# Modulation prologue computed feature-major: transposed adaLN products, one gathered store of the four late modulation rows, and the waits rearranged around them

A Trainium2 kernel in raw Bass, reviewed for correctness before it was run.

## The reference

~~~python
import numpy as np
import jax
import jax.numpy as jnp
def _softmax(x, axis=-1):
    return jax.nn.softmax(x, axis=axis)
def _gelu(x):
    return jax.nn.gelu(x, approximate=True)
def _silu(x):
    return jax.nn.silu(x)
def _sigmoid(x):
    return jax.nn.sigmoid(x)
def _layernorm(x, axis=-1, eps=1e-05):
    m = jnp.mean(x, axis=axis, keepdims=True)
    v = jnp.var(x, axis=axis, keepdims=True)
    return (x - m) / jnp.sqrt(v + eps)
def _scatter_add(tgt, idx, src, axis=0):
    return tgt.at[idx].add(src)
def _segment_sum(src, seg, n):
    return jax.ops.segment_sum(src, seg, n)
kernel_name = 'mk_adaln_d1_jaxref_r8_a32c88'
def setup_inputs(seed: int=0):
    np.random.seed(seed)
    _w = jnp.asarray
    def _L0_attn_setup():
        import jax, jax.numpy as jnp
        import numpy as np
        HIDDEN = 512
        N_HEADS = 32
        KV_HEADS = 8
        HEAD_DIM = 128
        LOW_RANK = 64
        TOP_K_ROPE = 32
        ROPE_THETA = 10000.0
        B, S = (2, 256)
        GROUPS = N_HEADS // KV_HEADS
        _half = HEAD_DIM // 2
        _m = np.ones(_half, dtype=bool)
        _m[:TOP_K_ROPE] = False
        _m = np.concatenate([_m, _m])
        NOPE_MASK = np.tile(_m, KV_HEADS)
        ROPE_IDX = jnp.asarray(np.where(~NOPE_MASK)[0])
        NOPE_IDX = jnp.asarray(np.where(NOPE_MASK)[0])
        R_DIM = int((~NOPE_MASK).sum())
        C_DIM = LOW_RANK * KV_HEADS
        def _rope_tables(seq_len, dtype):
            inv_freq = 1.0 / ROPE_THETA ** (np.arange(0, HEAD_DIM, 2, dtype=np.float32) / HEAD_DIM)
            pos = np.arange(seq_len, dtype=np.float32)
            freqs = np.outer(pos, inv_freq)
            emb = np.concatenate([freqs, freqs], axis=-1)
            return (jnp.asarray(np.cos(emb), dtype), jnp.asarray(np.sin(emb), dtype))
        def _rotate_half(x):
            x1, x2 = (x[..., :HEAD_DIM // 2], x[..., HEAD_DIM // 2:])
            return jnp.concatenate([-x2, x1], axis=-1)
        key = jax.random.key(seed)
        ks = jax.random.split(key, 7)
        s = 0.02
        return {'hidden_states': jax.random.normal(ks[0], (B, S, HIDDEN), jnp.float32), 'Wq': jax.random.normal(ks[1], (N_HEADS * HEAD_DIM, HIDDEN), jnp.float32) * s, 'Wkr': jax.random.normal(ks[2], (R_DIM, HIDDEN), jnp.float32) * s, 'Wdk': jax.random.normal(ks[3], (C_DIM, HIDDEN), jnp.float32) * s, 'Wupk': jax.random.normal(ks[4], (KV_HEADS * HEAD_DIM - R_DIM, C_DIM), jnp.float32) * s, 'Wupv': jax.random.normal(ks[5], (KV_HEADS * HEAD_DIM, C_DIM), jnp.float32) * s, 'Wo': jax.random.normal(ks[6], (HIDDEN, N_HEADS * HEAD_DIM), jnp.float32) * s}
    _L0_attn_in = _L0_attn_setup()
    def _L0_ffn_setup():
        import jax, jax.numpy as jnp
        import numpy as np
        K_TOP = 8
        key = jax.random.key(seed)
        k1, k2, k3 = jax.random.split(key, 3)
        B, S, H, E = (4, 512, 512, 64)
        hidden_states = jax.random.normal(k1, (B, S, H), dtype=jnp.float32)
        router_weight = jax.random.normal(k2, (E, H), dtype=jnp.float32)
        router_bias = jnp.zeros((E,), dtype=jnp.float32)
        expert_bias = jax.random.normal(k3, (E, H), dtype=jnp.float32) * 0.1
        return {'hidden_states': hidden_states, 'router_weight': router_weight, 'router_bias': router_bias, 'expert_bias': expert_bias}
    _L0_ffn_in = _L0_ffn_setup()
    _L0_c = _w((lambda *s: np.random.randn(*s).astype(np.float32) * 0.05)(4, 512))
    _L0_wmod = _w((lambda *s: np.random.randn(*s).astype(np.float32) * 0.05)(512, 6 * 512) * 512 ** (-0.5))
    _d = {'L0_attn_hidden_states': _L0_attn_in['hidden_states'], 'L0_attn_Wq': _L0_attn_in['Wq'], 'L0_attn_Wkr': _L0_attn_in['Wkr'], 'L0_attn_Wdk': _L0_attn_in['Wdk'], 'L0_attn_Wupk': _L0_attn_in['Wupk'], 'L0_attn_Wupv': _L0_attn_in['Wupv'], 'L0_attn_Wo': _L0_attn_in['Wo'], 'L0_ffn_router_weight': _L0_ffn_in['router_weight'], 'L0_ffn_router_bias': _L0_ffn_in['router_bias'], 'L0_ffn_expert_bias': _L0_ffn_in['expert_bias'], 'L0_c': _L0_c, 'L0_wmod': _L0_wmod}
    _x0 = _d['L0_attn_hidden_states']
    _d['L0_attn_hidden_states'] = jax.random.normal(jax.random.fold_in(jax.random.key(seed), 1), (4, 512, 512), dtype=_x0.dtype)
    del _x0
    return _d
def reference(L0_attn_hidden_states, L0_attn_Wq, L0_attn_Wkr, L0_attn_Wdk, L0_attn_Wupk, L0_attn_Wupv, L0_attn_Wo, L0_ffn_router_weight, L0_ffn_router_bias, L0_ffn_expert_bias, L0_c, L0_wmod):
    def _L0_attn_ref(hidden_states, Wq, Wkr, Wdk, Wupk, Wupv, Wo):
        import jax, jax.numpy as jnp
        import numpy as np
        HIDDEN = 512
        N_HEADS = 32
        KV_HEADS = 8
        HEAD_DIM = 128
        LOW_RANK = 64
        TOP_K_ROPE = 32
        ROPE_THETA = 10000.0
        B, S = (2, 256)
        GROUPS = N_HEADS // KV_HEADS
        _half = HEAD_DIM // 2
        _m = np.ones(_half, dtype=bool)
        _m[:TOP_K_ROPE] = False
        _m = np.concatenate([_m, _m])
        NOPE_MASK = np.tile(_m, KV_HEADS)
        ROPE_IDX = jnp.asarray(np.where(~NOPE_MASK)[0])
        NOPE_IDX = jnp.asarray(np.where(NOPE_MASK)[0])
        R_DIM = int((~NOPE_MASK).sum())
        C_DIM = LOW_RANK * KV_HEADS
        def _rope_tables(seq_len, dtype):
            inv_freq = 1.0 / ROPE_THETA ** (np.arange(0, HEAD_DIM, 2, dtype=np.float32) / HEAD_DIM)
            pos = np.arange(seq_len, dtype=np.float32)
            freqs = np.outer(pos, inv_freq)
            emb = np.concatenate([freqs, freqs], axis=-1)
            return (jnp.asarray(np.cos(emb), dtype), jnp.asarray(np.sin(emb), dtype))
        def _rotate_half(x):
            x1, x2 = (x[..., :HEAD_DIM // 2], x[..., HEAD_DIM // 2:])
            return jnp.concatenate([-x2, x1], axis=-1)
        bsz, q_len, _ = hidden_states.shape
        dt = hidden_states.dtype
        q = (hidden_states @ Wq.T).reshape(bsz, q_len, N_HEADS, HEAD_DIM).transpose(0, 2, 1, 3)
        k_r0 = hidden_states @ Wkr.T
        key_flat = jnp.zeros((bsz, q_len, KV_HEADS * HEAD_DIM), dt).at[..., ROPE_IDX].set(k_r0)
        k = key_flat.reshape(bsz, q_len, KV_HEADS, HEAD_DIM).transpose(0, 2, 1, 3)
        cos, sin = _rope_tables(q_len, dt)
        cos, sin = (cos[None, None], sin[None, None])
        q = q * cos + _rotate_half(q) * sin
        k = k * cos + _rotate_half(k) * sin
        k_r = k.transpose(0, 2, 1, 3).reshape(bsz, q_len, KV_HEADS * HEAD_DIM)[..., ROPE_IDX]
        c_kv = hidden_states @ Wdk.T
        k_c = c_kv @ Wupk.T
        v = (c_kv @ Wupv.T).reshape(bsz, q_len, KV_HEADS, HEAD_DIM).transpose(0, 2, 1, 3)
        key_full = jnp.zeros((bsz, q_len, KV_HEADS * HEAD_DIM), dt).at[..., NOPE_IDX].set(k_c).at[..., ROPE_IDX].set(k_r)
        k = key_full.reshape(bsz, q_len, KV_HEADS, HEAD_DIM).transpose(0, 2, 1, 3)
        k = jnp.repeat(k, GROUPS, axis=1)
        v = jnp.repeat(v, GROUPS, axis=1)
        scale = 1.0 / jnp.sqrt(jnp.asarray(HEAD_DIM, dt))
        scores = jnp.einsum('bhqd,bhkd->bhqk', q, k) * scale
        causal = jnp.tril(jnp.ones((q_len, q_len), bool))
        scores = jnp.where(causal[None, None], scores, jnp.asarray(-1000000000.0, dt))
        attn = jax.nn.softmax(scores, axis=-1)
        out = jnp.einsum('bhqk,bhkd->bhqd', attn, v)
        out = out.transpose(0, 2, 1, 3).reshape(bsz, q_len, N_HEADS * HEAD_DIM)
        return out @ Wo.T
    def _L0_ffn_ref(hidden_states, router_weight, router_bias, expert_bias):
        import jax, jax.numpy as jnp
        import numpy as np
        K_TOP = 8
        B, S, H = hidden_states.shape
        E = router_weight.shape[0]
        T = B * S
        flat = hidden_states.reshape(T, H)
        logits = jnp.einsum('th,eh->te', flat, router_weight) + router_bias
        scores = jax.nn.softmax(logits, axis=-1)
        topk_w, topk_idx = jax.lax.top_k(scores, K_TOP)
        w_sum = topk_w.sum(axis=-1, keepdims=True)
        w_dense = jnp.zeros((T, E), dtype=scores.dtype).at[jnp.arange(T)[:, None], topk_idx].add(topk_w)
        bias_mix = jnp.einsum('te,eh->th', w_dense, expert_bias)
        out = flat * w_sum + bias_mix
        return out.reshape(B, S, H)
    x = L0_attn_hidden_states
    mod = (_silu(L0_c) @ L0_wmod).reshape(L0_c.shape[0], 6, 1, -1)
    sa, ca, ga, sb, cb, gb = (mod[:, 0], mod[:, 1], mod[:, 2], mod[:, 3], mod[:, 4], mod[:, 5])
    ga = (2 * (ga >= 0) - 1) * jnp.maximum(jnp.abs(ga), 0.25)
    gb = (2 * (gb >= 0) - 1) * jnp.maximum(jnp.abs(gb), 0.25)
    h = _layernorm(x, axis=-1) * (1 + ca) + sa
    x = x + ga * _L0_attn_ref(h, L0_attn_Wq, L0_attn_Wkr, L0_attn_Wdk, L0_attn_Wupk, L0_attn_Wupv, L0_attn_Wo)
    h = _layernorm(x, axis=-1) * (1 + cb) + sb
    x = x + gb * _L0_ffn_ref(h, L0_ffn_router_weight, L0_ffn_router_bias, L0_ffn_expert_bias)
    return x
_drawn_inputs = setup_inputs
def setup_inputs(seed=0):
    import zlib
    import numpy as np
    out = dict(_drawn_inputs(seed))
    spreads = {'L0_ffn_router_bias': (0.0, 2.0)}
    factors = {'L0_attn_Wq': 8.0,
     'L0_attn_Wkr': 8.0,
     'L0_attn_Wdk': 7.543,
     'L0_attn_Wupk': 8.0,
     'L0_attn_Wupv': 7.451,
     'L0_attn_Wo': 7.397,
     'L0_ffn_router_weight': 60.347,
     'L0_ffn_expert_bias': 59.908}
    for name, (base, spread) in spreads.items():
        noise = np.random.default_rng([zlib.crc32(name.encode()), seed]).standard_normal(out[name].shape)
        drawn = base * np.exp(spread * noise) if base else spread * noise
        out[name] = jnp.asarray(drawn.astype(out[name].dtype))
    for name, factor in factors.items():
        out[name] = (out[name] * factor).astype(out[name].dtype)
    return out
~~~

## The kernel before

This version passed the check below.

Parts that the change does not touch are left out, as marked.

~~~python
from contextlib import ExitStack
import numpy as np
import concourse.bass as bass
from concourse import mybir
F32 = mybir.dt.float32
F32R = mybir.dt.float32r
ALU = mybir.AluOpType
ACT = mybir.ActivationFunctionType
P = 128
BATCH, SEQ, HID = 4, 512, 512
HEADS, KV, HD = 32, 8, 128
GROUP = HEADS // KV
LOW = 64
ROPE_HALF = 32
EXPERTS = 64
CH = HID // P
QT = SEQ // P
TILES = BATCH * QT
STEPS = BATCH * GROUP
NOPE = HD - 2 * ROPE_HALF
KVC = NOPE + HD
CAUSAL = P * QT * (QT + 1) // 2
SCALE = 1.0 / float(np.sqrt(np.float32(HD)))
EPS = 1e-5
MASKED = -1e30
LOWEST = -3e38
CHUNKS = ["wo0", "wo1", "wo2", "wo3", "wk", "wq0", "wv", "wq1", "wq2", "wq3"]
CHUNK_STEP = {1: [0, 1], 2: [2], 3: [3], 10: [4, 5], 11: [6], 12: [7], 13: [8], 14: [9]}
HALVES = [(3, 2), (1, 0)]
FIRST_CHUNKS = CHUNKS[4:]
def q_offset(qt):
    return P * qt * (qt + 1) // 2
KEY_ORDER = [0, 1, 3, 2]
KEY_OFFSET = {0: 0, 1: 512, 3: 896, 2: 1024}
class Mark:
    def __init__(self, ctx, nc, name, per=1, stride=STEPS, start=0):
        self.sem, self.per, self.stride, self.start = ctx.enter_context(nc.semaphore(name)), per, stride, start
    def up(self, instruction):
        instruction.then_inc(self.sem, 1)
    def wait(self, engine, t, n=None):
        g, k = t
        n = self.per if n is None else n
        constant = self.start + self.per * k + n
        if isinstance(g, int):
            value = self.per * self.stride * g + constant
            if value > 0:
                engine.wait_ge(self.sem, value)
        else:
            assert constant > 0
            engine.wait_ge(self.sem, g * (self.per * self.stride) + constant)
class Count:
    def __init__(self, ctx, nc, name):
        self.sem, self.value = ctx.enter_context(nc.semaphore(name)), 0
    def up(self, instruction, by=1):
        instruction.then_inc(self.sem, by)
        self.value += by
        return self.value
    def wait(self, engine, value=None):
        engine.wait_ge(self.sem, self.value if value is None else value)
def build(nc, A, out):
    pe, act, dve, pool, sp = nc.tensor, nc.scalar, nc.vector, nc.gpsimd, nc.sync
    ctx = ExitStack()
    with ctx:
        def mark(name, per=1, stride=STEPS, start=0):
            return Mark(ctx, nc, name, per, stride, start)
        def count(name):
            return Count(ctx, nc, name)
        F_RING, W_RING = 5, 4
        base = (nc.sbuf_base + 63) // 64 * 64
        class Region:
            def __init__(self, start):
                self.at = start
            def take(self, name, shape, dt=F32):
                t = nc.alloc_sbuf_tensor_at(name, shape, dt, offset=self.at)
                self.at += (4 * int(np.prod(shape[1:])) + 31) // 32 * 32
                return t
        whole = Region(base)
        ident = whole.take("ident", [P, P])
        cos_t = whole.take("cos_t", [P, SEQ])
        sin_t = whole.take("sin_t", [P, SEQ])
        mask = whole.take("mask", [P, SEQ])
        y = whole.take("y", [P, TILES, HID])
        modT = whole.take("modT", [P, 2, CH, BATCH])
        stage = [whole.take(f"stage{i}", [P, HID]) for i in range(2)]
        hi_start = whole.at
        lo_start = hi_start + 4 * BATCH * CH * SEQ
        hT = [whole.take(f"hT_{p}", [P, BATCH * CH, SEQ], F32R) for p in ("hi", "lo")]
        wq = [whole.take(f"wq_{p}", [P, GROUP, CH, HD], F32R) for p in ("hi", "lo")]
        wk = [whole.take(f"wk_{p}", [P, CH, HD], F32R) for p in ("hi", "lo")]
        wv = [whole.take(f"wv_{p}", [P, CH, HD], F32R) for p in ("hi", "lo")]
        wo_at = whole.at
        wo = [whole.take(f"wo_{p}", [P, GROUP, HID], F32R) for p in ("hi", "lo")]
        shared = whole.at
        OT = [whole.take(f"OT_{p}", [P, GROUP, SEQ], F32R) for p in ("hi", "lo")]
        PT = [whole.take(f"PT_{p}", [P, CAUSAL], F32R) for p in ("hi", "lo")]
        probs_at = [whole.at + 4 * CAUSAL * i for i in range(3)]
        probs = [whole.take(f"probs{i}", [P, CAUSAL]) for i in range(2)]
        qT1_at = whole.at + 2 * 4 * SEQ
        qT = [[whole.take(f"qT_{p}{i}", [P, SEQ], F32R) for p in ("hi", "lo")] for i in range(2)]
        kT = [whole.take(f"kT_{p}", [P, SEQ], F32R) for p in ("hi", "lo")]
        v = [whole.take(f"v_{p}", [P, QT, HD], F32R) for p in ("hi", "lo")]
        kv_raw = whole.take("kv_raw", [P, SEQ])
        wait_slot = whole.take("wait_slot", [P, QT])
        kv_rot = whole.take("kv_rot", [P, SEQ])
        rot_c = whole.take("rot_c", [P, SEQ])
        rot_s = whole.take("rot_s", [P, SEQ])
        row_max, neg_max, row_sum, row_inv = (
            [whole.take(f"{n}{i}", [P, QT]) for i in range(2)] for n in ("row_max", "neg_max", "row_sum", "row_inv"))
        router_bias = whole.take("router_bias", [P, EXPERTS])
        small = [whole.take(f"small{i}", [P, 9]) for i in range(F_RING)]
        top8 = [whole.take(f"top8_{i}", [P, 8]) for i in range(F_RING)]
        bn6 = [whole.take(f"bn6_{i}", [P, 6]) for i in range(F_RING)]
        minus_half = whole.take("minus_half", [P, 1])
        assert whole.at <= nc.sbuf_usable_end
        hT_bytes = 4 * CH * SEQ
        after0 = Region(lo_start)
        experts = after0.take("experts", [EXPERTS, HID])
        router = after0.take("router", [P, CH, EXPERTS])
        logit, rest, weight = ([after0.take(f"{n}{i}", [P, EXPERTS]) for i in range(W_RING)]
                               for n in ("logit", "rest", "weight"))
        weightT = [after0.take(f"weightT{i}", [EXPERTS, P]) for i in range(W_RING)]
        assert after0.at <= lo_start + hT_bytes
        after1 = Region(lo_start + hT_bytes)
        after2 = Region(lo_start + 2 * hT_bytes)
        h2 = [(after1 if i < F_RING - 1 else after2).take(f"h2_{i}", [P, HID]) for i in range(F_RING)]
        gate1, shift2, scale2, gate2 = [], [], [], []
        for b in range(BATCH):
            under = Region(hi_start + b * hT_bytes)
            for tiles, n in ((gate1, "gate1"), (shift2, "shift2"), (scale2, "scale2"), (gate2, "gate2")):
                tiles.append(under.take(f"{n}_{b}", [P, HID]))
        x_in, h2T = stage[0], stage[1]
        under_OT = Region(shared)
        wdk = under_OT.take("wdk", [P, CH, HID])
        wup = [under_OT.take(f"wup{i}", [P, CH, 2 * KVC]) for i in range(2)]
        wc_out = [under_OT.take(f"wc_out{i}", [P, 2 * KVC]) for i in range(4)]
        assert under_OT.at <= probs_at[0]
        under_probs0 = Region(probs_at[0])
        modrow = under_probs0.take("modrow", [BATCH, 2, HID])
        assert under_probs0.at <= probs_at[1]
        under_probs1 = Region(probs_at[1])
        h_raw = [under_probs1.take(f"h_raw{i}", [P, SEQ]) for i in range(2)]
        c_in = under_probs1.take("c_in", [P, CH, BATCH])
        c_exp = under_probs1.take("c_exp", [P, CH, BATCH])
        c_silu = under_probs1.take("c_silu", [P, CH, BATCH])
        stats = under_probs1.take("stats", [P, QT, 6])
        mean_var = under_probs1.take("mean_var", [P, TILES, 2])
        ve = under_probs1.take("ve", [P, TILES])
        rstd = under_probs1.take("rstd", [P, TILES])
        power = under_probs1.take("power", [P, TILES])
        assert under_probs1.at <= probs_at[2]
        under_qT1 = Region(qT1_at)
        gate_a = under_qT1.take("gate_a", [BATCH, HID])
        gate_b = under_qT1.take("gate_b", [BATCH, HID])
        wmod = []
        for j, at in enumerate((hi_start + 2 * hT_bytes, lo_start + 2 * hT_bytes,
                                hi_start + 3 * hT_bytes, lo_start + 3 * hT_bytes, wo_at, wo_at + 4 * GROUP * HID)):
            wmod.append(Region(at).take(f"wmod{j}", [P, CH, HID]))
        bank = {n: ctx.enter_context(nc.psum_tensor(f"bank_{n}", [P, 512], F32))
                for n in ("ta", "tb", "s3", "s2", "s1", "q", "pv", "x")}
        wc_d = nc.dram_tensor("wc_scratch", [KV, P, CH, KVC], F32).ap()
        mod_d = nc.dram_tensor("mod_scratch", [4, BATCH, HID], F32).ap()
        d_ident = count("d_ident")
        d_const, d_c, d_wdk = count("d_const"), count("d_c"), count("d_wdk")
        d_x = [count(f"d_x{b}") for b in range(BATCH)]
        d_wmod = [count(f"d_wmod{j}") for j in range(6)]
        d_wup = [count(f"d_wup{i}") for i in range(2)]
        d_wc = [count(f"d_wc{i}") for i in range(4)]
        d_mod = [count(f"d_mod{i}") for i in range(2)]
        pe_mod, pe_comb, pe_xt, pe_modT = count("pe_mod"), count("pe_comb"), count("pe_xt"), count("pe_modT")
        act_pro, act_comb, act_h = count("act_pro"), count("act_comb"), count("act_h")
        dve_pro, dve_mod, dve_ln, dve_xn, dve_h = (count("dve_pro"), count("dve_mod"), count("dve_ln"),
                                                   count("dve_xn"), count("dve_h"))
        pool_ln, pool_h = count("pool_ln"), count("pool_h")
        x_tiles = A["x"].rearrange("(b j p) n -> b p j n", p=P, j=QT)
        wmod_v = A["wmod"].rearrange("(c p) (j n) -> j p c n", p=P, n=HID)
        def load_wmod(j):
            d_wmod[j].up(sp.dma_start(wmod[j][:], wmod_v[j]), 16)
        def load_wup(n):
            if n >= 2:
                pe_comb.wait(sp, CH * (n - 1))
            d_wup[n % 2].up(sp.dma_start(wup[n % 2][:], A["wup"][n]), 16)
        def load_x(b):
            d_x[b].up(sp.dma_start(y[:, QT * b:QT * b + QT, :], x_tiles[b]), 16)
        d_c.up(act.dma_start(c_in[:], A["c"]), 16)
# ... lines 185 to 187 left out
        load_wmod(0)
        d_ident.up(act.dma_start(ident[:], A["ident"]), 16)
        load_wmod(1)
        load_x(1)
        load_wup(1)
        d_c.wait(act)
        act_pro.up(act.activation(c_exp[:], c_in[:], ACT.Exp, scale=-1.0))
        act_pro.wait(dve)
        n = dve_pro.up(dve.tensor_scalar(c_exp[:], c_exp[:], 1.0, None, ALU.add))
        dve_pro.wait(dve, n)
        n = dve_pro.up(dve.reciprocal(c_exp[:], c_exp[:]))
        dve_pro.wait(dve, n)
        silu_ready = dve_pro.up(dve.tensor_tensor(c_silu[:], c_in[:], c_exp[:], ALU.mult))
        dve_pro.up(dve.memset(power[:], -0.5))
        power_ready = dve_pro.value
        def modulation(j):
            ps = bank["ta" if j % 2 == 0 else "tb"]
            dve_pro.wait(pe, silu_ready)
            d_wmod[j].wait(pe, 16)
            if j >= 2:
                dve_mod.wait(pe, mod_read[j - 2])
            for c in range(CH):
                mm = pe.matmul(ps[0:BATCH, :], c_silu[:, c, :], wmod[j][:, c, :], start=(c == 0), stop=(c == CH - 1))
            pe_mod.up(mm)
            pe_mod.wait(dve, j + 1)
            where = modrow[:, j % 2, :]
            if j in (2, 3):
                pe_modT.wait(dve, 1)
            if j >= 4:
                dve.wait_ge(d_mod[j % 2].sem, 16)
            if j in (0, 3):
                mod_read.append(dve_mod.up(dve.tensor_copy(where, ps[0:BATCH, :])))
            elif j in (1, 4):
                mod_read.append(dve_mod.up(dve.tensor_scalar(where, ps[0:BATCH, :], 1.0, None, ALU.add)))
            else:
                if j == 5:
                    dve_mod.wait(dve, gate_read[0])
                dve_mod.up(dve.tensor_scalar(gate_a[:], ps[0:BATCH, :], 0.0, 2.0, ALU.is_ge, ALU.mult))
                dve_mod.wait(dve)
                mod_read.append(dve_mod.up(dve.scalar_tensor_tensor(
                    out=gate_b[:], in0=gate_a[:], scalar=-1.0, in1=ps[0:BATCH, :], op0=ALU.add, op1=ALU.mult)))
                dve_mod.wait(dve)
                dve_mod.up(dve.tensor_scalar(gate_b[:], gate_b[:], 0.25, None, ALU.max))
                dve_mod.wait(dve)
                gate_read.append(dve_mod.up(dve.scalar_tensor_tensor(
                    out=where, in0=gate_a[:], scalar=-1.0, in1=gate_b[:], op0=ALU.add, op1=ALU.mult)))
            mod_done.append(dve_mod.value)
        def store_modulation(j):
            act.wait_ge(dve_mod.sem, mod_done[j])
            d_mod[j % 2].up(act.dma_start(mod_d[j - 2], modrow[:, j % 2, :]), 16)
        mod_read, mod_done, gate_read = [], [], []
        def transpose_modulation():
            dve_mod.wait(pe)
            d_ident.wait(pe)
            for j in range(2):
                for c in range(CH):
                    o = (j * CH + c) * BATCH
                    mm = pe.transpose(bank["q"][:, o:o + BATCH], modrow[:, j, c * P:(c + 1) * P],
                                      ident[0:BATCH, 0:BATCH])
            pe_modT.up(mm)
            pe_modT.wait(dve)
            modT_ready.append(dve_pro.up(dve.tensor_copy(modT[:].rearrange("p j c b -> p (j c b)"),
                                                         bank["q"][:, 0:2 * CH * BATCH])))
        modT_ready = []
        def layer_norm(b):
            d_x[b].wait(dve, 16)
            for j in range(QT):
                m = dve.bn_stats(stats[:, j, :], y[:, QT * b + j, :])
            dve_ln.up(m)
            dve_ln.wait(dve)
            for j in range(QT):
                m = dve.bn_aggr(mean_var[:, QT * b + j, :], stats[:, j, :])
            dve_ln.up(m)
            dve_ln.wait(pool)
            dve_pro.wait(pool, power_ready)
            s = slice(QT * b, QT * b + QT)
            n = pool_ln.up(pool.tensor_scalar(ve[:, s], mean_var[:, s, 1], EPS, None, ALU.add))
            pool_ln.wait(pool, n)
            n = pool_ln.up(pool.tensor_tensor(rstd[:, s], ve[:, s], power[:, s], ALU.pow))
            pool_ln.wait(dve, n)
            for j in range(QT):
                i = QT * b + j
                m = dve.tensor_scalar(y[:, i, :], y[:, i, :], mean_var[:, i, 0:1], rstd[:, i:i + 1],
                                      ALU.subtract, ALU.mult)
            dve_xn.up(m)
        def transpose_h(n):
            b, c = n // CH, n % CH
            ps = bank["s1" if n % 2 == 0 else "pv"]
            dve_xn.wait(pe, b + 1)
            if n >= 2:
                dve_h.wait(pe, n - 1)
            for j in range(QT):
                mm = pe.transpose(ps[:, j * P:(j + 1) * P], y[:, QT * b + j, c * P:(c + 1) * P], ident[:])
            pe_xt.up(mm)
            pe_xt.wait(dve, n + 1)
            if n == 0:
                dve_pro.wait(dve, modT_ready[0])
            if n >= 2:
                pool_h.wait(dve, n - 1)
            dve_h.up(dve.tensor_scalar(h_raw[n % 2][:], ps[:], modT[:, 1, c, b:b + 1], modT[:, 0, c, b:b + 1],
                                       ALU.mult, ALU.add))
            dve_h.wait(act, n + 1)
            if c == 0 and b >= 2:
                pe_mod.wait(act, 2 * (b - 1))
            act_h.up(act.activation(hT[0][:, n, :], h_raw[n % 2][:], ACT.Copy))
            act_h.wait(pool, n + 1)
            pool_h.up(pool.tensor_tensor(hT[1][:, n, :], h_raw[n % 2][:], hT[0][:, n, :].bitcast(F32),
                                         ALU.subtract))
            if c == CH - 1:
                pe_xt.wait(pool, n + 1)
                m = pool.memset(y[:, QT * b:QT * b + QT, :], 0.0)
                if b == BATCH - 1:
                    dve_y.up(m)
        def combine(i):
# ... lines 302 to 305 left out
            if c == 0:
                pe.wait_ge(d_wup[n % 2].sem, 16 * (n // 2 + 1))
            if i >= 2:
                act_comb.wait(pe, i - 1)
            for m in range(CH):
                mm = pe.matmul(ps[:, 0:2 * KVC], wdk[:, m, c * P:(c + 1) * P], wup[n % 2][:, m, :],
                               start=(m == 0), stop=(m == CH - 1))
            pe_comb.up(mm)
            pe_comb.wait(act, i + 1)
            if i >= 4:
                act.wait_ge(d_wc[i % 4].sem, 16 * (i // 4))
            act_comb.up(act.activation(wc_out[i % 4][:], ps[:, 0:2 * KVC], ACT.Copy))
            act_comb.wait(act, i + 1)
            d_wc[i % 4].up(act.dma_start(wc_d[2 * n:2 * n + 2, :, c, :].rearrange("g p k -> p g k"),
                                         wc_out[i % 4][:].rearrange("p (g k) -> p g k", g=2)), 16)
        COMBINED = KV // 2 * CH
        COMBINE_BANKS = ["s3", "s2"] * (COMBINED // 2 - 1) + ["ta", "tb"]
        act_w = mark("act_w", 1, len(CHUNKS))
        pool_w = mark("pool_w", 1, len(CHUNKS))
        d_w = [ctx.enter_context(nc.semaphore(f"d_w{i}")) for i in range(2)]
        parts = [2 if c == "wk" else 1 for c in CHUNKS]
        FIRST = len(FIRST_CHUNKS)
        def chunk_event(i):
# ... lines 329 to 336 left out
        def chunk_load(g, name, slot, free):
# ... lines 338 to 345 left out
            elif name == "wv":
                src = wc_rows[bass.ts(g, P), :].rearrange("p (c k) -> p c k", c=CH)[:, :, NOPE:KVC]
                sp.dma_start(to[:].rearrange("p (c k) -> p c k", c=CH), src).then_inc(d_w[slot], 16)
            else:
                cols = to[:].rearrange("p (a k) -> p a k", k=2 * ROPE_HALF)
                rope = A["wkr"][bass.ts(g, P), :].rearrange("p (a k) -> p a k", k=ROPE_HALF)
                sp.dma_start(cols[:, :, 0:ROPE_HALF], rope).then_inc(d_w[slot], 16)
                nope = wc_rows[bass.ts(g, P), :].rearrange("p (c k) -> p c k", c=CH)[:, :, 0:NOPE]
                for_c = to[:].rearrange("p (c a k) -> p c a k", c=CH, a=2)[:, :, :, ROPE_HALF:2 * ROPE_HALF]
                sp.dma_start(for_c, nope.rearrange("p c (a k) -> p c a k", a=2)).then_inc(d_w[slot], 16)
        wc_rows = wc_d.rearrange("g p c k -> (g p) (c k)")
        def chunk_target(name):
            n = int(name[2]) if name[-1].isdigit() else 0
            flat = {"wo": lambda w: wo[w][:, n, :],
                    "wq": lambda w: wq[w][:, n].rearrange("p c d -> p (c d)"),
# ... lines 361 to 363 left out
        def chunk_split(name, slot, landed, event, free):
            hi, lo = chunk_target(name)
            act.wait_ge(d_w[slot], landed)
            free()
            act_w.up(act.activation(hi, stage[slot][:], ACT.Copy))
            act_w.wait(pool, event)
            pool_w.up(pool.tensor_tensor(lo, stage[slot][:], hi.bitcast(F32), ALU.subtract))
# ... lines 371 to 406 left out
        def q_proj(t):
# ... lines 408 to 410 left out
            if b == 0:
                i = CHUNKS.index(f"wq{h}")
                shift = 0 if k < STEPS else 1
                pool_w.wait(pe, (g, len(CHUNKS) * (shift - 1) + chunk_event(i)), 1)
            for c in range(CH):
                for n, (w, x) in enumerate(passes(wq, hT)):
                    mm = pe.matmul(bank["q"][:], w[:, h, c, :], x[:, b * CH + c, :],
                                   start=(c == 0 and n == 0), stop=(c == CH - 1 and n == 2))
            pe_qp.up(mm)
        def q_rope(t):
            pe_qp.wait(dve, t)
            pool_q.wait(dve, before(t))
            dve.tensor_tensor(rot_c[:], bank["q"][:], cos_t[:], ALU.mult)
            dve.tensor_tensor(rot_s[0:64, :], bank["q"][64:128, :], sin_t[64:128, :], ALU.mult)
            dve_r.up(dve.tensor_tensor(rot_s[64:128, :], bank["q"][0:64, :], sin_t[0:64, :], ALU.mult))
            dve_r.wait(pool, t)
            pool_a.up(pool.tensor_tensor(rot_c[:], rot_c[:], rot_s[:], ALU.add))
        def q_split(t):
            hi, lo = qT[t[1] % 2]
            pool_a.wait(act, t)
            pe_s.wait(act, before(t, 2))
            act_q.up(act.activation(hi[:], rot_c[:], ACT.Copy))
            act_q.wait(pool, t)
            pool_q.up(pool.tensor_tensor(lo[:], rot_c[:], hi[:].bitcast(F32), ALU.subtract))
        def project(u, weights, chunk):
            g, b = u
            if b % BATCH == 0:
                shift = 0 if b < BATCH else 1
                pool_w.wait(pe, (g, len(CHUNKS) * (shift - 1) + chunk_event(CHUNKS.index(chunk))), 1)
            for c in range(CH):
                for n, (w, x) in enumerate(passes(weights, hT)):
                    mm = pe.matmul(bank["x"][:], w[:, c, :], x[:, (b % BATCH) * CH + c, :],
                                   start=(c == 0 and n == 0), stop=(c == CH - 1 and n == 2))
            return mm
        def k_proj(u):
            dve_y.wait(pe, before(u, 2))
# ... lines 447 to 450 left out
        def v_raw(u):
            pe_v.wait(act, u)
            act_k.wait(act, u)
            pool_k.wait(act, u)
            act_vraw.up(act.activation(kv_raw[:], bank["x"][:], ACT.Copy))
        def k_rope(u):
            ps = bank["x"]
# ... lines 458 to 488 left out
        QUERY_ORDER = [3, 2, 1, 0]
        def scores(t, middle=lambda: None):
            pool_q.wait(pe, t)
            if t[1] % GROUP == 0:
# ... lines 493 to 503 left out
        def mask_and_max(t, half):
            m = t[1] % 2
            for qt in HALVES[half]:
                if qt:
                    pe_s.wait(dve, t, 4 if qt == 1 else 4 - qt)
                    dve.memset(wait_slot[:, qt:qt + 1], 0.0)
                ins = dve.tensor_tensor_reduce(row(t, qt), score_bank[qt], mask[:, SEQ - (qt + 1) * P:], 1.0, LOWEST,
# ... lines 511 to 533 left out
        T_PARTS = [("ta", [0]), ("tb", [1, 3]), ("ta", [2])]
# ... lines 535 to 609 left out
        class Tiles:
            def __init__(self, name):
                self.sem = ctx.enter_context(nc.semaphore(name))
            def up(self, instruction):
                instruction.then_inc(self.sem, 1)
            def wait(self, engine, i):
                if i >= 0:
                    engine.wait_ge(self.sem, min(i, TILES - 1) + 1)
        (gated, x1, stat, aggregated, with_eps, root, normed, scaled, shifted, transposed, h2T_copy, logits_done,
         bias, minus_max, exp_done, top_done, replaced, chosen, weighed, wT, wT_copy, mix_done, mixed, gated2,
# ... lines 620 to 681 left out
        def ffn_norm(i, with_pool=True):
# ... lines 683 to 685 left out
            if i in (0, F_RING - 1):
                pe_qp.wait(dve, (KV - 1, (2 if i == 0 else 3) * GROUP - 1))
            if i >= F_RING:
                d_out[m].wait(dve, 16 * (i // F_RING))
# ... lines 690 to 756 left out
        def ffn_weights_T(i, ps):
            weighed.wait(pe, i)
            wT.up(pe.transpose(bank[ps][0:EXPERTS, 0:P], weight[i % W_RING][:], ident[:]))
        @real
        def ffn_weights_copy(i, ps):
            wT.wait(act, i)
            mix_done.wait(act, i - W_RING)
            wT_copy.up(act.activation(weightT[i % W_RING][:], bank[ps][0:EXPERTS, 0:P], ACT.Copy))
        @real
        def ffn_mix(i, ps):
# ... lines 767 to 769 left out
        def ffn_out(i, ps, by=pool):
# ... lines 771 to 773 left out
            mixed.up(dve.scalar_tensor_tensor(out=h2[m][:], in0=h2[m][:], scalar=small[m][:, 8:9],
                                              in1=bank[ps][:], op0=ALU.mult, op1=ALU.add))
            if by is pool:
                mixed.wait(pool, i)
                gated2.up(pool.tensor_tensor(h2[m][:], h2[m][:], gate2[b][:], ALU.mult))
                gated2.wait(pool, i)
                out_done.up(pool.tensor_tensor(h2[m][:], h2[m][:], y[:, i, :], ALU.add))
                out_done.wait(sp, i)
            else:
                mixed.wait(dve, i)
                dve_end.up(dve.tensor_tensor(h2[m][:], h2[m][:], gate2[b][:], ALU.mult))
                dve_end.wait(dve)
                dve_end.up(dve.tensor_tensor(h2[m][:], h2[m][:], y[:, i, :], ALU.add))
                dve_end.wait(sp)
            d_out[m].up(sp.dma_start(out_rows[i], h2[m][:]), 16)
        def step(g, k, last=False, first=False):
# ... lines 790 to 795 left out
            has2 = not last or k + 2 < STEPS
            n = k - GROUP - 1 if last and k > GROUP else None
            transpose_part(t, 0)
            transpose_part(t, 1)
            if has1:
                if n is not None:
                    bias.wait(pe, n - 3)
                    wT_copy.wait(pe, n - 4)
                    mixed.wait(pe, n - 5)
                scores(nxt1, middle=lambda: transpose_part(t, 2))
            else:
                transpose_part(t, 2)
            if has3:
                if n is not None:
                    h2T_copy.wait(pe, n - 2)
                q_proj(nxt3)
# ... lines 812 to 817 left out
            if more and h == 3:
                v_transpose(un)
            if n is not None:
                dve_s.wait(pe, nxt1 if has1 else t)
                ffn_logits(n - 2, "s2")
                ffn_weights_T(n - 3, "s1")
                ffn_mix(n - 4, "s3")
            values(t)
            if n is not None:
                dve_r.wait(pe, nxt3 if has3 else final)
                h2T_copy.wait(pe, n - 2)
                ffn_transpose(n - 1, "q")
            split_part(t, 0)
            split_part(t, 1)
            if n is not None:
                ffn_exp(n - 3)
                ffn_h2T(n - 2, "q")
# ... lines 835 to 854 left out
            if more and h == 2:
                k_split(un)
            if n is not None:
                ffn_top(n - 3)
                ffn_norm(n - 1)
# ... lines 860 to 869 left out
            if h == 0 and not first:
                add_out(before(u))
            if n is not None:
                ffn_bias(n - 2, "s2")
                ffn_weights_copy(n - 3, "s1")
                ffn_out(n - 4, "s3")
            if n is not None:
                ffn_x1(n)
                ffn_stats(n)
# ... lines 879 to 881 left out
        def split_chunks(g, k, last):
            for i in CHUNK_STEP.get(k, []):
# ... lines 884 to 886 left out
                def free(name=name):
# ... lines 888 to 891 left out
                    elif name == "wk":
                        pe_k.wait(act, (g, BATCH - 1))
                    else:
                        pe_qp.wait(act, (g, STEPS - GROUP + int(name[2])))
                chunk_split(name, i % 2, dma_value(g, i), (g, chunk_event(i)), free)
        def group_loads(g, last=False):
            for i, name in enumerate(CHUNKS):
                if last and i >= 4:
                    break
                def stage_free(i=i):
                    pool_w.wait(sp, (g, chunk_event(i) - 2), 1)
                chunk_load(g if i < 4 else g + 1, name, i % 2, stage_free)
        zero = (0, 0)
        rot_clear = dve_pro.up(dve.memset(kv_rot[:], 0.0))
        half_ready = dve_pro.up(dve.memset(minus_half[:], -0.5))
        def split_first(i):
            chunk_split(FIRST_CHUNKS[i], i % 2, first_dma_value(i), (0, i), lambda: None)
        def load_first(i):
            def stage_free():
                if i >= 2:
                    pool_w.wait(sp, (0, i - 2), 1)
                if FIRST_CHUNKS[i] in ("wk", "wv"):
                    for w in d_wc:
                        w.wait(sp, 16)
            chunk_load(0, FIRST_CHUNKS[i], i % 2, stage_free)
        def key_start():
            pool_h.wait(pe, CH)
            k_proj(zero)
            dve_pro.wait(dve, rot_clear)
            d_const.wait(dve, 48)
            k_rope(zero)
        def key_end():
            k_nope(zero)
            k_split(zero)
        def query(n):
            if n == 0:
                dve_pro.wait(pe, modT_ready[0])
            q_proj((0, n))
            q_rope((0, n))
        def query_end(n):
            if n == 1:
                dve_mod.wait(act, mod_done[5])
            q_split((0, n))
        def first_scores():
            dve_h.wait(pe, BATCH * CH - 1)
            act_comb.wait(pe, COMBINED - 2)
            scores(zero)
            for w in d_mod:
                w.wait(dve, 32)
            for half in (0, 1):
                mask_and_max(zero, half)
                exponentials(zero, half)
            for half in (0, 1):
                invert_sums(zero, half)
                normalise(zero, half)
        def combine_late(i):
            for j in (4, 5):
                dve_mod.wait(pe, mod_read[j])
            combine(i)
        C, M, H, W = combine, modulation, transpose_h, split_first
        for stage_, *args in (
                (layer_norm, 0), (C, 0), (C, 1), (C, 2), (C, 3), (M, 0), (M, 1), (transpose_modulation,),
                (H, 0), (H, 1), (layer_norm, 1), (C, 4), (H, 2), (H, 3), (W, 0),
                (C, 5), (H, 4), (C, 6), (H, 5), (W, 1), (C, 7), (H, 6), (H, 7),
                (key_start,), (M, 2), (layer_norm, 2), (key_end,), (W, 2), (C, 8), (C, 9), (store_modulation, 2),
                (H, 8), (v_proj, zero), (v_raw, zero), (H, 9), (M, 3), (W, 3), (v_transpose, zero), (query, 0),
                (store_modulation, 3), (H, 10), (layer_norm, 3), (C, 10), (query_end, 0), (H, 11), (M, 4), (W, 4),
                (C, 11), (H, 12), (store_modulation, 4), (M, 5), (query, 1), (C, 12), (H, 13), (store_modulation, 5),
                (query_end, 1), (C, 13), (H, 14), (W, 5), (H, 15), (first_scores,), (query, 2), (combine_late, 14),
                (query_end, 2), (combine_late, 15)):
            stage_(*args)
        load_first(0)
        load_first(1)
        load_wmod(2)
        for dst, name in ((cos_t, "cos"), (sin_t, "sin"), (mask, "mask")):
            d_const.up(sp.dma_start(dst[:], A[name]), 16)
        load_x(2)
        load_wmod(3)
        load_first(2)
        load_wup(2)
        load_x(3)
        load_first(3)
        load_wmod(4)
# ... lines 975 to 982 left out
        pool_h.wait(dve)
        pe_mod.wait(act)
        for w in d_wc:
            w.wait(act)
            w.wait(sp)
        dve_pro.wait(pool, half_ready)
        dve_y.wait(dve, (0, -1))
        step(0, 0, first=True)
# ... lines 991 to 1032 left out
        ffn_logits(c, "s2")
        ffn_transpose(d, "ta")
        ffn_top(b)
        ffn_h2T(d, "ta")
        ffn_bias(c, "s2")
        wT_copy.wait(pe, a)
        ffn_weights_T(b, "s1")
        ffn_logits(d, "tb")
        ffn_exp(c)
        ffn_weights_copy(b, "s1")
        ffn_out(a, "s3")
        ffn_bias(d, "tb")
        ffn_mix(b, "pv")
        ffn_top(c)
# ... lines 1047 to 1054 left out
        ffn_out(c, "q", dve)
        ffn_mix(d, "ta")
        ffn_out(d, "ta", dve)
        for w in d_out:
            w.wait(sp)
def kernel(L0_attn_hidden_states, L0_attn_Wq, L0_attn_Wkr, L0_attn_Wdk, L0_attn_Wupk, L0_attn_Wupv, L0_attn_Wo,
           L0_ffn_router_weight, L0_ffn_router_bias, L0_ffn_expert_bias, L0_c, L0_wmod):
    import concourse.bacc as bacc
    from concourse.bass_utils import run_bass_kernel_spmd
    def lay(a, shape=None):
        a = np.ascontiguousarray(a)
        return a if shape is None else a.reshape(shape)
    upk = np.asarray(L0_attn_Wupk).reshape(KV, NOPE, HID)
    upv = np.asarray(L0_attn_Wupv).reshape(KV, HD, HID)
    up = np.concatenate([upk, upv], axis=1).reshape(KV // 2, 2 * KVC, CH, P).transpose(0, 3, 2, 1)
    inv_freq = 1.0 / 10000.0 ** (np.arange(0, HD, 2, dtype=np.float32) / HD)
    freqs = np.outer(np.arange(SEQ, dtype=np.float32), inv_freq)
    emb = np.concatenate([freqs, freqs], axis=-1)
    sign = np.concatenate([np.ones(HD // 2, np.float32), -np.ones(HD // 2, np.float32)])[:, None]
    causal = np.zeros((P, SEQ), np.float32)
    causal[:, SEQ - P:] = np.where(np.tril(np.ones((P, P), bool)), 0.0, MASKED)
    arrays = {
        "x": lay(L0_attn_hidden_states, (BATCH * SEQ, HID)),
        "c": lay(np.asarray(L0_c).T.reshape(CH, P, BATCH).transpose(1, 0, 2)),
        "wmod": lay(L0_wmod),
        "wq": lay(np.asarray(L0_attn_Wq).reshape(HEADS, HD, CH, P).transpose(0, 3, 2, 1), (HEADS * P, HID)),
        "wkr": lay(np.asarray(L0_attn_Wkr).reshape(KV, 2 * ROPE_HALF, CH, P).transpose(0, 3, 2, 1),
                   (KV * P, CH * 2 * ROPE_HALF)),
# ... lines 1083 to 1090 left out
        "mask": causal,
        "ident": np.eye(P, dtype=np.float32),
    }
    nc = bacc.Bacc("TRN2", target_bir_lowering=False, num_devices=1)
    aps = {n: nc.dram_tensor(f"in_{n}", a.shape, F32, kind="ExternalInput").ap() for n, a in arrays.items()}
    out = nc.dram_tensor("out_y", (BATCH * SEQ, HID), F32, kind="ExternalOutput").ap()
    build(nc, aps, out)
    r = run_bass_kernel_spmd(nc, [{f"in_{n}": a for n, a in arrays.items()}], core_ids=[0])
    return r.results[0]["out_y"].reshape(BATCH, SEQ, HID)
~~~

## The change

The six modulation products are now computed with the weight block as the stationary operand, so each result lands with features on partitions and only 16 columns wide. The first two go straight from PSUM into `modT`, which removes the row staging and the eight small transposes through bank `q`. The four late ones gather in `late`, are transposed once through bank `ta`, and leave in a single DMA to `mod_d`. The gate scratch moves from under `qT[1]` to under `probs[0]`, and several waits go away with the old stages.

~~~diff
--- before.py
+++ after.py
@@ -65,8 +65,9 @@
             return Mark(ctx, nc, name, per, stride, start)
         def count(name):
             return Count(ctx, nc, name)
         F_RING, W_RING = 5, 4
+        LATE = 4
         base = (nc.sbuf_base + 63) // 64 * 64
         class Region:
             def __init__(self, start):
                 self.at = start
@@ -94,9 +95,8 @@
         OT = [whole.take(f"OT_{p}", [P, GROUP, SEQ], F32R) for p in ("hi", "lo")]
         PT = [whole.take(f"PT_{p}", [P, CAUSAL], F32R) for p in ("hi", "lo")]
         probs_at = [whole.at + 4 * CAUSAL * i for i in range(3)]
         probs = [whole.take(f"probs{i}", [P, CAUSAL]) for i in range(2)]
-        qT1_at = whole.at + 2 * 4 * SEQ
         qT = [[whole.take(f"qT_{p}{i}", [P, SEQ], F32R) for p in ("hi", "lo")] for i in range(2)]
         kT = [whole.take(f"kT_{p}", [P, SEQ], F32R) for p in ("hi", "lo")]
         v = [whole.take(f"v_{p}", [P, QT, HD], F32R) for p in ("hi", "lo")]
         kv_raw = whole.take("kv_raw", [P, SEQ])
@@ -134,9 +134,12 @@
         wup = [under_OT.take(f"wup{i}", [P, CH, 2 * KVC]) for i in range(2)]
         wc_out = [under_OT.take(f"wc_out{i}", [P, 2 * KVC]) for i in range(4)]
         assert under_OT.at <= probs_at[0]
         under_probs0 = Region(probs_at[0])
-        modrow = under_probs0.take("modrow", [BATCH, 2, HID])
+        late = under_probs0.take("late", [P, LATE, BATCH * CH])
+        late_rows = under_probs0.take("late_rows", [LATE * BATCH * CH, P])
+        gate_a = under_probs0.take("gate_a", [P, BATCH * CH])
+        gate_b = under_probs0.take("gate_b", [P, BATCH * CH])
         assert under_probs0.at <= probs_at[1]
         under_probs1 = Region(probs_at[1])
         h_raw = [under_probs1.take(f"h_raw{i}", [P, SEQ]) for i in range(2)]
         c_in = under_probs1.take("c_in", [P, CH, BATCH])
@@ -147,27 +150,24 @@
         ve = under_probs1.take("ve", [P, TILES])
         rstd = under_probs1.take("rstd", [P, TILES])
         power = under_probs1.take("power", [P, TILES])
         assert under_probs1.at <= probs_at[2]
-        under_qT1 = Region(qT1_at)
-        gate_a = under_qT1.take("gate_a", [BATCH, HID])
-        gate_b = under_qT1.take("gate_b", [BATCH, HID])
         wmod = []
         for j, at in enumerate((hi_start + 2 * hT_bytes, lo_start + 2 * hT_bytes,
                                 hi_start + 3 * hT_bytes, lo_start + 3 * hT_bytes, wo_at, wo_at + 4 * GROUP * HID)):
             wmod.append(Region(at).take(f"wmod{j}", [P, CH, HID]))
         bank = {n: ctx.enter_context(nc.psum_tensor(f"bank_{n}", [P, 512], F32))
                 for n in ("ta", "tb", "s3", "s2", "s1", "q", "pv", "x")}
         wc_d = nc.dram_tensor("wc_scratch", [KV, P, CH, KVC], F32).ap()
-        mod_d = nc.dram_tensor("mod_scratch", [4, BATCH, HID], F32).ap()
+        mod_d = nc.dram_tensor("mod_scratch", [LATE, BATCH, HID], F32).ap()
         d_ident = count("d_ident")
         d_const, d_c, d_wdk = count("d_const"), count("d_c"), count("d_wdk")
         d_x = [count(f"d_x{b}") for b in range(BATCH)]
         d_wmod = [count(f"d_wmod{j}") for j in range(6)]
         d_wup = [count(f"d_wup{i}") for i in range(2)]
         d_wc = [count(f"d_wc{i}") for i in range(4)]
-        d_mod = [count(f"d_mod{i}") for i in range(2)]
-        pe_mod, pe_comb, pe_xt, pe_modT = count("pe_mod"), count("pe_comb"), count("pe_xt"), count("pe_modT")
+        d_mod = count("d_mod")
+        pe_mod, pe_comb, pe_xt, pe_late = count("pe_mod"), count("pe_comb"), count("pe_xt"), count("pe_late")
         act_pro, act_comb, act_h = count("act_pro"), count("act_comb"), count("act_h")
         dve_pro, dve_mod, dve_ln, dve_xn, dve_h = (count("dve_pro"), count("dve_mod"), count("dve_ln"),
                                                    count("dve_xn"), count("dve_h"))
         pool_ln, pool_h = count("pool_ln"), count("pool_h")
@@ -200,56 +200,46 @@
         silu_ready = dve_pro.up(dve.tensor_tensor(c_silu[:], c_in[:], c_exp[:], ALU.mult))
         dve_pro.up(dve.memset(power[:], -0.5))
         power_ready = dve_pro.value
         def modulation(j):
-            ps = bank["ta" if j % 2 == 0 else "tb"]
+            ps = bank["ta" if j % 2 == 0 else "tb"][:, 0:CH * BATCH]
             dve_pro.wait(pe, silu_ready)
             d_wmod[j].wait(pe, 16)
             if j >= 2:
                 dve_mod.wait(pe, mod_read[j - 2])
-            for c in range(CH):
-                mm = pe.matmul(ps[0:BATCH, :], c_silu[:, c, :], wmod[j][:, c, :], start=(c == 0), stop=(c == CH - 1))
+            for f in range(CH):
+                cols = ps[:, f * BATCH:(f + 1) * BATCH] if j < 2 else ps.rearrange("p (b f) -> p b f", f=CH)[:, :, f]
+                for c in range(CH):
+                    mm = pe.matmul(cols, wmod[j][:, c, f * P:(f + 1) * P], c_silu[:, c, :],
+                                   start=(c == 0), stop=(c == CH - 1))
             pe_mod.up(mm)
             pe_mod.wait(dve, j + 1)
-            where = modrow[:, j % 2, :]
-            if j in (2, 3):
-                pe_modT.wait(dve, 1)
-            if j >= 4:
-                dve.wait_ge(d_mod[j % 2].sem, 16)
+            where = modT[:, j].rearrange("p c b -> p (c b)") if j < 2 else late[:, j - 2]
             if j in (0, 3):
-                mod_read.append(dve_mod.up(dve.tensor_copy(where, ps[0:BATCH, :])))
+                mod_read.append(dve_mod.up(dve.tensor_copy(where, ps)))
             elif j in (1, 4):
-                mod_read.append(dve_mod.up(dve.tensor_scalar(where, ps[0:BATCH, :], 1.0, None, ALU.add)))
+                mod_read.append(dve_mod.up(dve.tensor_scalar(where, ps, 1.0, None, ALU.add)))
             else:
                 if j == 5:
-                    dve_mod.wait(dve, gate_read[0])
-                dve_mod.up(dve.tensor_scalar(gate_a[:], ps[0:BATCH, :], 0.0, 2.0, ALU.is_ge, ALU.mult))
+                    dve_mod.wait(dve, mod_read[4])
+                dve_mod.up(dve.tensor_scalar(gate_a[:], ps, 0.0, 2.0, ALU.is_ge, ALU.mult))
                 dve_mod.wait(dve)
                 mod_read.append(dve_mod.up(dve.scalar_tensor_tensor(
-                    out=gate_b[:], in0=gate_a[:], scalar=-1.0, in1=ps[0:BATCH, :], op0=ALU.add, op1=ALU.mult)))
+                    out=gate_b[:], in0=gate_a[:], scalar=-1.0, in1=ps, op0=ALU.add, op1=ALU.mult)))
                 dve_mod.wait(dve)
                 dve_mod.up(dve.tensor_scalar(gate_b[:], gate_b[:], 0.25, None, ALU.max))
                 dve_mod.wait(dve)
-                gate_read.append(dve_mod.up(dve.scalar_tensor_tensor(
-                    out=where, in0=gate_a[:], scalar=-1.0, in1=gate_b[:], op0=ALU.add, op1=ALU.mult)))
-            mod_done.append(dve_mod.value)
-        def store_modulation(j):
-            act.wait_ge(dve_mod.sem, mod_done[j])
-            d_mod[j % 2].up(act.dma_start(mod_d[j - 2], modrow[:, j % 2, :]), 16)
-        mod_read, mod_done, gate_read = [], [], []
-        def transpose_modulation():
+                dve_mod.up(dve.scalar_tensor_tensor(
+                    out=where, in0=gate_a[:], scalar=-1.0, in1=gate_b[:], op0=ALU.add, op1=ALU.mult))
+        def store_modulation():
             dve_mod.wait(pe)
             d_ident.wait(pe)
-            for j in range(2):
-                for c in range(CH):
-                    o = (j * CH + c) * BATCH
-                    mm = pe.transpose(bank["q"][:, o:o + BATCH], modrow[:, j, c * P:(c + 1) * P],
-                                      ident[0:BATCH, 0:BATCH])
-            pe_modT.up(mm)
-            pe_modT.wait(dve)
-            modT_ready.append(dve_pro.up(dve.tensor_copy(modT[:].rearrange("p j c b -> p (j c b)"),
-                                                         bank["q"][:, 0:2 * CH * BATCH])))
-        modT_ready = []
+            pe_late.up(pe.transpose(bank["ta"][0:LATE * BATCH * CH, 0:P], late[:].rearrange("p j n -> p (j n)"), ident[:]))
+            pe_late.wait(act)
+            late_copied = act_pro.up(act.activation(late_rows[:], bank["ta"][0:LATE * BATCH * CH, 0:P], ACT.Copy))
+            act_pro.wait(act, late_copied)
+            d_mod.up(act.dma_start(mod_d.rearrange("j b (f p) -> (j b f) p", p=P), late_rows[:]), 16)
+        mod_read = []
         def layer_norm(b):
             d_x[b].wait(dve, 16)
             for j in range(QT):
                 m = dve.bn_stats(stats[:, j, :], y[:, QT * b + j, :])
@@ -280,9 +270,9 @@
                 mm = pe.transpose(ps[:, j * P:(j + 1) * P], y[:, QT * b + j, c * P:(c + 1) * P], ident[:])
             pe_xt.up(mm)
             pe_xt.wait(dve, n + 1)
             if n == 0:
-                dve_pro.wait(dve, modT_ready[0])
+                dve_mod.wait(dve, mod_read[1])
             if n >= 2:
                 pool_h.wait(dve, n - 1)
             dve_h.up(dve.tensor_scalar(h_raw[n % 2][:], ps[:], modT[:, 1, c, b:b + 1], modT[:, 0, c, b:b + 1],
                                        ALU.mult, ALU.add))
@@ -923,41 +913,36 @@
         def key_end():
             k_nope(zero)
             k_split(zero)
         def query(n):
-            if n == 0:
-                dve_pro.wait(pe, modT_ready[0])
             q_proj((0, n))
             q_rope((0, n))
         def query_end(n):
-            if n == 1:
-                dve_mod.wait(act, mod_done[5])
             q_split((0, n))
         def first_scores():
             dve_h.wait(pe, BATCH * CH - 1)
             act_comb.wait(pe, COMBINED - 2)
             scores(zero)
-            for w in d_mod:
-                w.wait(dve, 32)
+            d_mod.wait(dve, 16)
             for half in (0, 1):
                 mask_and_max(zero, half)
                 exponentials(zero, half)
             for half in (0, 1):
                 invert_sums(zero, half)
                 normalise(zero, half)
         def combine_late(i):
-            for j in (4, 5):
-                dve_mod.wait(pe, mod_read[j])
+            dve_mod.wait(pe, mod_read[5])
+            act_pro.wait(pe)
             combine(i)
         C, M, H, W = combine, modulation, transpose_h, split_first
         for stage_, *args in (
-                (layer_norm, 0), (C, 0), (C, 1), (C, 2), (C, 3), (M, 0), (M, 1), (transpose_modulation,),
+                (layer_norm, 0), (C, 0), (C, 1), (C, 2), (C, 3), (M, 0), (M, 1),
                 (H, 0), (H, 1), (layer_norm, 1), (C, 4), (H, 2), (H, 3), (W, 0),
                 (C, 5), (H, 4), (C, 6), (H, 5), (W, 1), (C, 7), (H, 6), (H, 7),
-                (key_start,), (M, 2), (layer_norm, 2), (key_end,), (W, 2), (C, 8), (C, 9), (store_modulation, 2),
+                (key_start,), (M, 2), (layer_norm, 2), (key_end,), (W, 2), (C, 8), (C, 9),
                 (H, 8), (v_proj, zero), (v_raw, zero), (H, 9), (M, 3), (W, 3), (v_transpose, zero), (query, 0),
-                (store_modulation, 3), (H, 10), (layer_norm, 3), (C, 10), (query_end, 0), (H, 11), (M, 4), (W, 4),
-                (C, 11), (H, 12), (store_modulation, 4), (M, 5), (query, 1), (C, 12), (H, 13), (store_modulation, 5),
+                (H, 10), (layer_norm, 3), (C, 10), (query_end, 0), (H, 11), (M, 4), (W, 4),
+                (C, 11), (H, 12), (M, 5), (query, 1), (C, 12), (H, 13), (store_modulation,),
                 (query_end, 1), (C, 13), (H, 14), (W, 5), (H, 15), (first_scores,), (query, 2), (combine_late, 14),
                 (query_end, 2), (combine_late, 15)):
             stage_(*args)
         load_first(0)
~~~

## The check

The check is the build for the chip, then a run in the instruction-level simulator with its race detector on. The run must end, and the outputs must be finite and agree with the reference within bounds. The ways it can end:

A. it passes
B. a data race: two accesses to the same memory (SBUF, PSUM or DRAM) that nothing orders, a PSUM bank conflict among them
C. a semaphore race: a wait that different increments can meet, or an increment or clear that is not ordered with a wait and can change what the wait sees
D. deadlock or hang: instructions wait on each other for ever, whether the build finds the cycle, the simulator stops, or the run times out
E. NaN or inf turns up in an output or on the way
F. wrong values: finite, but they differ from the reference by more than the check allows
G. a read of memory that was never written or still holds another tile's data, or an access out of bounds
H. the build refuses the kernel: no space, an operand or instruction that the hardware rules do not allow, or a check of the builder such as low-precision accumulation
I. the chip stops the program with an error

## The review, before the run

**Layout.** For `j < 2`, the product for block `f` lands at column `f * BATCH + b`. This matches `modT[:, j].rearrange("p c b -> p (c b)")`, and `transpose_h` still reads shift from index 0 and 1+scale from index 1. For `j >= 2` the column is `b * CH + f`. The single transpose makes row `j*16 + b*4 + f`, which is the order of `mod_d.rearrange("j b (f p) -> (j b f) p", p=P)`. All 64 columns of `late` are written before the transpose. Safe.

**PSUM accumulation.** The four groups of one product share a bank, and each `start` clears the bank's written-bits. The groups run one after another and data is not cleared, so the Trainium skill's PSUM page allows this. Output is 128 by 4 fp32. Safe.

**`dve_mod` counts.** After j=0..5 the values are 1, 2, 6, 7, 8, 12, and `mod_read` is [1, 2, 4, 7, 8, 10].
- PE reuse of `ta` for j=2 and j=4 waits for 1 and 4. Reuse of `tb` for j=3 and j=5 waits for 2 and 7. All cover the PSUM reads.
- Gate scratch reuse at j=5 waits for 8, past the gate of j=2, which ended at 6. Safe.

**Bank `ta` at the end.** `store_modulation` waits for all 12, so the read of j=4 is over. `combine_late(14)` writes `ta` after `act_pro.wait(pe)`, whose value is 2 by then: the exponential and the late copy. `combine_late(15)` writes `tb` after `mod_read[5]` = 10. Safe.

**`probs[0]` overlay.** `first_scores` has DVE wait for `d_mod` at 16 before writing `row(zero, qt)`. That follows the DMA, the ACT copy, the PE transpose and all of `dve_mod`, so `late`, `late_rows` and the gates are finished. The removed ACT wait in `query_end(1)` protected gate scratch that no longer lies under `qT[1]`. Safe.

**Bank `q`.** Nothing writes it before `query(0)` now, so dropping the `modT_ready` wait is fine. DVE's use of `modT` is guarded by `dve_mod.wait(dve, mod_read[1])`.

**Deadlock.** PE's wait for 12 depends on DVE finishing M5, which needs only earlier PE work. ACT then follows PE, and DVE follows the DMA. No cycle.

**`ident`.** This is the least trustworthy place. `ident` is written by `d_ident.up(act.dma_start(ident[:], A["ident"]), 16)`. Before the change, PE waited for it in `transpose_modulation`, which ran ahead of `(H, 0)`. That stage is deleted and its `d_ident.wait(pe)` now sits in `store_modulation`, after `(H, 13)`.

`transpose_h(0)` passes `ident[:]` to `pe.transpose`, and its PE waits are only `dve_xn.wait(pe, b + 1)` and, from n=2, `dve_h`. Looking for another path to the DMA's completion:
- `dve_xn` comes from `d_x`, an SP load, and from `power`.
- `modulation` waits for `silu_ready`, which rests on `d_c`, and for `d_wmod`; neither is `d_ident`.
- The visible part of `combine` waits for `d_wup` and `act_comb`. The four hidden lines most plausibly hold the index, the bank and the `wdk` wait.
- ACT only issues the ident DMA, and issuing it proves nothing about its landing. The DMA page says that only the full completion count shows that data has landed and that DMAs are not ordered by their queue.

So the transposes from H 0 through H 4 read `ident` with nothing ordering them after its DMA write. The 64 KiB transfer very likely lands before the 1 MiB `wmod` blocks that precede H 0, so values would probably come out right. A race detector that follows semaphore ordering should still report a DMA write against a PE read. Only unusual timing would turn it into a read of unwritten bytes.

Chances: A 8%, B 84%, C 1%, D 1%, E 1%, F 1%, G 3%, H 1%, I 0%.

Forecast: B

## The result

The version failed with a data race.

~~~text
RaceCondition: Single-core race (core 0)
READ(ident_49) without proper synchronization with prior op WRITE(ident_49) that updates d_ident to 16, but this READ only waited on d_ident >= 0. The prior op is SDMA packets on HWDGE queue of Activation (qActDynamicHW) engines 0,1,2,3,4,5,6,7,8,9,10,11,12,13,14,15 (#1 on engine 0).
Prior Instruction I-182 : ACT DMACopy out=[dt.float32@ident_49_set:[[128, 128], [1, 128]]] in=[dt.float32@in_ident_set:[[128, 128], [1, 128]]] queue=qActDynamicHW mode=Copy oob_is_err=True cce_op=AluOpType.bypass single_packet=False ant_dge_precooked=True  update:S[d_ident]+=16
Current Instruction I-294 :  PE Matmult wait:S[dve_xn]>=1 out=[dt.float32@bank_s1_set:[[512, 128], [1, 128]]] in=[dt.float32@ident_49_set:[[128, 128], [1, 128]], dt.float32@y_53_set:[[8192, 128], [1, 128]]] start_tensor_calc=True stop_tensor_calc=True is_transpose=True tile_size=(128, 128) tile_position=(0, 0) 
~~~

## The repair

A later version passed the same check. Against the failing version:

~~~diff
--- before.py
+++ after.py
@@ -226,19 +226,18 @@
                 mod_read.append(dve_mod.up(dve.scalar_tensor_tensor(
                     out=gate_b[:], in0=gate_a[:], scalar=-1.0, in1=ps, op0=ALU.add, op1=ALU.mult)))
                 dve_mod.wait(dve)
                 dve_mod.up(dve.tensor_scalar(gate_b[:], gate_b[:], 0.25, None, ALU.max))
                 dve_mod.wait(dve)
                 dve_mod.up(dve.scalar_tensor_tensor(
                     out=where, in0=gate_a[:], scalar=-1.0, in1=gate_b[:], op0=ALU.add, op1=ALU.mult))
         def store_modulation():
             dve_mod.wait(pe)
-            d_ident.wait(pe)
             pe_late.up(pe.transpose(bank["ta"][0:LATE * BATCH * CH, 0:P], late[:].rearrange("p j n -> p (j n)"), ident[:]))
             pe_late.wait(act)
             late_copied = act_pro.up(act.activation(late_rows[:], bank["ta"][0:LATE * BATCH * CH, 0:P], ACT.Copy))
             act_pro.wait(act, late_copied)
             d_mod.up(act.dma_start(mod_d.rearrange("j b (f p) -> (j b f) p", p=P), late_rows[:]), 16)
         mod_read = []
         def layer_norm(b):
             d_x[b].wait(dve, 16)
             for j in range(QT):
@@ -258,18 +257,20 @@
             for j in range(QT):
                 i = QT * b + j
                 m = dve.tensor_scalar(y[:, i, :], y[:, i, :], mean_var[:, i, 0:1], rstd[:, i:i + 1],
                                       ALU.subtract, ALU.mult)
             dve_xn.up(m)
         def transpose_h(n):
             b, c = n // CH, n % CH
             ps = bank["s1" if n % 2 == 0 else "pv"]
             dve_xn.wait(pe, b + 1)
+            if n == 0:
+                d_ident.wait(pe)
             if n >= 2:
                 dve_h.wait(pe, n - 1)
             for j in range(QT):
                 mm = pe.transpose(ps[:, j * P:(j + 1) * P], y[:, QT * b + j, c * P:(c + 1) * P], ident[:])
             pe_xt.up(mm)
             pe_xt.wait(dve, n + 1)
             if n == 0:
                 dve_mod.wait(dve, mod_read[1])
             if n >= 2:
~~~

## Which parts matter

Each of these was run through the same check:

- only the part of the repair at lines 235 to 235 (from `d_ident.wait(pe)`) of the failing version: failed with a data race, as before
- only the part of the repair at lines 267 to 267 (from `if n >= 2:`) of the failing version: passed the check

## Why

**The fault.** `ident` is filled by one DMA on the ACT queue, `d_ident.up(act.dma_start(ident[:], A["ident"]), 16)`. PE may read it only once `d_ident` has reached 16.

Before the change, PE's first visible reader of `ident` was `transpose_modulation`, which began with `dve_mod.wait(pe)` and `d_ident.wait(pe)`. It stood ahead of `(H, 0)` in the stage list. Because PE takes its instructions in program order, that one wait also covered every later PE read of `ident`, in `transpose_h` and elsewhere.

The change deletes that stage, since `modT` is now written straight from PSUM. The `d_ident.wait(pe)` line moves into `store_modulation`, which stands after `(H, 13)`. The stage list now runs `(M, 0), (M, 1)`, then `(H, 0)`.

`transpose_h(0)` passes `ident[:]` to `pe.transpose` after only `dve_xn.wait(pe, b + 1)`. The earlier visible PE waits rest on other data: `silu_ready` on `d_c`, `d_wmod[j]` on the weight blocks, and in `combine` `d_wup` and `act_comb`.

**The message.** The flagged PE instruction waits for `S[dve_xn]>=1`, so b is 0 and n lies in 0 to 3. It writes `bank_s1`, so n is even: 0 or 2. The code for n = 2 adds a `dve_h` wait and comes later, so the first trip, n = 0, fits. The printed operands do not show which of its four `j` transposes it is.

The text "this READ only waited on d_ident >= 0" says that nothing PE had waited for implied that the `ident` DMA was complete. This also settles the left-out lines that run before `(H, 0)`, those of `combine` included: none of them supplied the order.

**The repair.** It has two parts.
- Adding `if n == 0:` and `d_ident.wait(pe)` inside `transpose_h` passed the check on its own. This is the fix. `Count.wait` takes the current value, which is 16 when the stage is emitted because the DMA was issued earlier in the code. The wait precedes the first transpose, and later PE reads follow it in PE's own order, so one wait serves H 0 through H 15, `store_modulation` and, if its left-out lines read `ident`, `v_transpose`.
- Deleting `d_ident.wait(pe)` from `store_modulation` on its own failed with a data race, as before. That line is redundant once the earlier wait exists, and removing it is tidying.

The added wait cures the fault. It makes PE wait for the DMA's full completion count, and the DMA is the only visible writer of `ident`. It does not merely hide the report.

The rest of the rewrite had nothing to do with the failure. The feature-major products, the `late` buffer, the single store, the overlay under `probs[0]` and the changed bank waits all stand unchanged in the version that passed.

**Not settled.** No run shows whether the values would have been wrong. The 64 KiB `ident` DMA stands before `load_wmod(1)` in the code, though ACT issues the one and SP the other, and PE waits for that 1 MiB block in `(M, 1)` before it reaches `(H, 0)`. The identity would therefore probably have landed in time, but this is not run. The detector named one pair. That the later transposes, up to H 4, were equally unordered follows from the code as far as it is shown and is not printed.

## On a chip

It could do harm: if the `ident` DMA were late, the first transposes would multiply by stale bytes and `hT` would be silently wrong, although PE's earlier wait for a 1 MiB weight block makes that unlikely. This rests on the code and on the Trainium skill's page "DMA: Bandwidth & Descriptors", which says that only the full completion count shows the data has landed and that nothing orders DMAs across engines; no chip run is shown.

## The review in hindsight

The review was right in both letter and cause. The deciding step was to ask what the deleted stage had guarded besides its own work: "That stage is deleted and its `d_ident.wait(pe)` now sits in `store_modulation`, after `(H, 13)`." It then looked for any other path from the DMA to PE and closed each one: `dve_xn` through `d_x`, `modulation` through `d_c` and `d_wmod`, and ACT's mere issue of the transfer. The message's "only waited on d_ident >= 0" confirms that search, and shows that the hidden lines of `combine`, whose contents the review could only guess, did not supply the order.

Its "Safe" verdicts on layout, `dve_mod` counts, banks and the `probs[0]` overlay are consistent with the repaired version, which leaves those parts alone and passed.

One small flaw is order: the `ident` finding came last, although it carried the most risk.

## What to carry to other kernels

When a stage is deleted or moved, list every wait it contained and ask which later instructions on that engine relied on it without repeating it. A wait for a constant loaded once by DMA, directly or through another engine that has waited for it, belongs before the first reader in each reading engine's program order, so recheck which reader is first after any reordering. A DMA that was issued early and is probably finished is still unordered until something that the reader's engine has waited for, directly or through another engine, implies that the DMA is complete.
